# Progress counters on the sync, vector and GpSimd queues, and a reworked start of the GpSimd block that fills the cleared and constant buffers

A Trainium2 kernel in raw Bass, reviewed for correctness before it was run.

## The reference

~~~python
import numpy as np
import jax
import jax.numpy as jnp
def _softmax(x, axis=-1):
    return jax.nn.softmax(x, axis=axis)
def _gelu(x):
    return jax.nn.gelu(x, approximate=True)
def _silu(x):
    return jax.nn.silu(x)
def _sigmoid(x):
    return jax.nn.sigmoid(x)
def _layernorm(x, axis=-1, eps=1e-05):
    m = jnp.mean(x, axis=axis, keepdims=True)
    v = jnp.var(x, axis=axis, keepdims=True)
    return (x - m) / jnp.sqrt(v + eps)
def _scatter_add(tgt, idx, src, axis=0):
    return tgt.at[idx].add(src)
def _segment_sum(src, seg, n):
    return jax.ops.segment_sum(src, seg, n)
kernel_name = 'mk_adaln_d1_jaxref_r4_099fac'
def setup_inputs(seed: int=0):
    np.random.seed(seed)
    _w = jnp.asarray
    def _L0_attn_setup():
        import jax, jax.numpy as jnp
        import numpy as np
        H, DK, DV, M = (8, 64, 64, 8)
        def _l2norm(x, eps=1e-06):
            return x * jax.lax.rsqrt(jnp.sum(x * x, axis=-1, keepdims=True) + eps)
        def _rotary(x, cos, sin):
            d = x.shape[-1] // 2
            x1, x2 = (x[..., :d], x[..., d:])
            c = cos[:, None]
            s = sin[:, None]
            return jnp.concatenate([x1 * c + x2 * s, -x1 * s + x2 * c], axis=-1)
        key = jax.random.key(seed)
        ks = jax.random.split(key, 11)
        B, T, D = (2, 512, 256)
        w = lambda k, shape, s=0.02: jax.random.normal(k, shape, jnp.float32) * s
        return {'hidden_states': jax.random.normal(ks[0], (B, T, D), jnp.float32), 'Wq': w(ks[1], (D, H * DK)), 'Wk': w(ks[2], (D, H * DK)), 'Wv': w(ks[3], (D, H * DV)), 'Wbeta': w(ks[4], (D, H * M)), 'Wtg': w(ks[5], (D, H * M)), 'mode_logits': w(ks[6], (H, M), 0.1), 'log_decay': w(ks[7], (H, M), 0.1), 'omega_log_scale': w(ks[8], (H, M), 0.1), 'Wg': w(ks[9], (D, H * DV)), 'Wo': w(ks[10], (H * DV, D))}
    _L0_attn_in = _L0_attn_setup()
    def _L0_ffn_setup():
        import jax, jax.numpy as jnp
        import numpy as np
        E = 8
        K = 2
        CAP_FACTOR = 1.0
        key = jax.random.key(seed)
        ks = jax.random.split(key, 5)
        B, T, C, H = (4, 512, 256, 1024)
        x = jax.random.normal(ks[0], (B, T, C), dtype=jnp.float32)
        Wr = jax.random.normal(ks[1], (C, E), dtype=jnp.float32) * 0.02
        br = jnp.zeros((E,), jnp.float32)
        W1 = jax.random.normal(ks[2], (E, C, H), dtype=jnp.float32) * 0.02
        b1 = jnp.zeros((E, H), jnp.float32)
        W2 = jax.random.normal(ks[3], (E, H, C), dtype=jnp.float32) * 0.02
        b2 = jnp.zeros((E, C), jnp.float32)
        return {'x': x, 'Wr': Wr, 'br': br, 'W1': W1, 'b1': b1, 'W2': W2, 'b2': b2}
    _L0_ffn_in = _L0_ffn_setup()
    _L0_c = _w((lambda *s: np.random.randn(*s).astype(np.float32) * 0.05)(1, 256))
    _L0_wmod = _w((lambda *s: np.random.randn(*s).astype(np.float32) * 0.05)(256, 6 * 256) * 256 ** (-0.5))
    _d = {'L0_attn_hidden_states': _L0_attn_in['hidden_states'], 'L0_attn_Wq': _L0_attn_in['Wq'], 'L0_attn_Wk': _L0_attn_in['Wk'], 'L0_attn_Wv': _L0_attn_in['Wv'], 'L0_attn_Wbeta': _L0_attn_in['Wbeta'], 'L0_attn_Wtg': _L0_attn_in['Wtg'], 'L0_attn_mode_logits': _L0_attn_in['mode_logits'], 'L0_attn_log_decay': _L0_attn_in['log_decay'], 'L0_attn_omega_log_scale': _L0_attn_in['omega_log_scale'], 'L0_attn_Wg': _L0_attn_in['Wg'], 'L0_attn_Wo': _L0_attn_in['Wo'], 'L0_ffn_Wr': _L0_ffn_in['Wr'], 'L0_ffn_br': _L0_ffn_in['br'], 'L0_ffn_W1': _L0_ffn_in['W1'], 'L0_ffn_b1': _L0_ffn_in['b1'], 'L0_ffn_W2': _L0_ffn_in['W2'], 'L0_ffn_b2': _L0_ffn_in['b2'], 'L0_c': _L0_c, 'L0_wmod': _L0_wmod}
    _x0 = _d['L0_attn_hidden_states']
    _d['L0_attn_hidden_states'] = jax.random.normal(jax.random.fold_in(jax.random.key(seed), 1), (1, 4096, 256), dtype=_x0.dtype)
    del _x0
    return _d
def reference(L0_attn_hidden_states, L0_attn_Wq, L0_attn_Wk, L0_attn_Wv, L0_attn_Wbeta, L0_attn_Wtg, L0_attn_mode_logits, L0_attn_log_decay, L0_attn_omega_log_scale, L0_attn_Wg, L0_attn_Wo, L0_ffn_Wr, L0_ffn_br, L0_ffn_W1, L0_ffn_b1, L0_ffn_W2, L0_ffn_b2, L0_c, L0_wmod):
    def _L0_attn_ref(hidden_states, Wq, Wk, Wv, Wbeta, Wtg, mode_logits, log_decay, omega_log_scale, Wg, Wo):
        import jax, jax.numpy as jnp
        import numpy as np
        H, DK, DV, M = (8, 64, 64, 8)
        def _l2norm(x, eps=1e-06):
            return x * jax.lax.rsqrt(jnp.sum(x * x, axis=-1, keepdims=True) + eps)
        def _rotary(x, cos, sin):
            d = x.shape[-1] // 2
            x1, x2 = (x[..., :d], x[..., d:])
            c = cos[:, None]
            s = sin[:, None]
            return jnp.concatenate([x1 * c + x2 * s, -x1 * s + x2 * c], axis=-1)
        x = hidden_states
        B, T, D = x.shape
        q = (x @ Wq).reshape(B, T, H, DK)
        k = (x @ Wk).reshape(B, T, H, DK)
        v = (x @ Wv).reshape(B, T, H, DV)
        beta = jax.nn.sigmoid((x @ Wbeta).reshape(B, T, H, M))
        tg = jax.nn.sigmoid((x @ Wtg).reshape(B, T, H, M))
        pair = jnp.arange(0, DK, 2, dtype=jnp.float32)
        inv_freq = 1.0 / 10000.0 ** (pair / DK)
        omega_scale = jnp.exp(omega_log_scale)
        pos = jnp.arange(T, dtype=jnp.float32)
        angles = pos[:, None, None, None] * omega_scale[None, :, :, None] * inv_freq
        cos = jnp.transpose(jnp.cos(angles), (2, 0, 1, 3))
        sin = jnp.transpose(jnp.sin(angles), (2, 0, 1, 3))
        scale = DK ** (-0.5)
        qr = _l2norm(_rotary(q, cos, sin)) * scale
        kr = _l2norm(_rotary(k, cos, sin))
        rho = jnp.exp(-jax.nn.softplus(log_decay))
        g = jnp.log(jnp.clip(tg * rho, 1e-06))
        qt = jnp.transpose(qr, (2, 0, 1, 3, 4))
        kt = jnp.transpose(kr, (2, 0, 1, 3, 4))
        vt = jnp.transpose(v, (1, 0, 2, 3))
        gt = jnp.transpose(g, (1, 3, 0, 2))
        bt = jnp.transpose(beta, (1, 3, 0, 2))
        def step(S, inp):
            q_t, k_t, v_t, b_g, b_beta = inp
            S = S * jnp.exp(b_g)[..., None, None]
            kv = jnp.einsum('mbhk,mbhkv->mbhv', k_t, S)
            dv = (v_t[None] - kv) * b_beta[..., None]
            S = S + k_t[..., :, None] * dv[..., None, :]
            o_t = jnp.einsum('mbhk,mbhkv->mbhv', q_t, S)
            return (S, o_t)
        S0 = jnp.zeros((M, B, H, DK, DV), jnp.float32)
        _, ys = jax.lax.scan(step, S0, (qt, kt, vt, gt, bt))
        mode_w = jax.nn.softmax(mode_logits, axis=-1)
        o = jnp.einsum('tmbhv,hm->bthv', ys, mode_w)
        gate = jax.nn.sigmoid((x @ Wg).reshape(B, T, H, DV))
        o = o * gate
        return o.reshape(B, T, H * DV) @ Wo
    def _L0_ffn_ref(x, Wr, br, W1, b1, W2, b2):
        import jax, jax.numpy as jnp
        import numpy as np
        E = 8
        K = 2
        CAP_FACTOR = 1.0
        B, T, C = x.shape
        N = B * T
        xf = x.reshape(N, C)
        logits = xf @ Wr + br
        topv, topi = jax.lax.top_k(logits, K)
        gates = jax.nn.softmax(topv, axis=-1)
        rw = jnp.zeros((N, E), xf.dtype).at[jnp.arange(N)[:, None], topi].set(gates)
        cap = int(N * K / E * CAP_FACTOR)
        sel = jax.nn.one_hot(topi, E, dtype=jnp.int32).sum(1)
        rank = jnp.cumsum(sel, axis=0) - sel
        keep = (sel > 0) & (rank < cap)
        tok = jnp.broadcast_to(jnp.arange(N, dtype=jnp.int32)[:, None], (N, E))
        eid = jnp.broadcast_to(jnp.arange(E, dtype=jnp.int32)[None, :], (N, E))
        rank_c = jnp.where(keep, rank, cap)
        buf = jnp.full((E, cap), N, dtype=jnp.int32)
        buf = buf.at[eid, rank_c].set(tok, mode='drop')
        xpad = jnp.concatenate([xf, jnp.zeros((1, C), xf.dtype)], axis=0)
        xg = xpad[buf]
        h = jax.nn.gelu(jnp.einsum('ecd,edh->ech', xg, W1) + b1[:, None, :], approximate=False)
        out = jnp.einsum('ech,ehd->ecd', h, W2) + b2[:, None, :]
        rw_pad = jnp.concatenate([rw, jnp.zeros((1, E), rw.dtype)], axis=0)
        w = rw_pad[buf, jnp.arange(E, dtype=jnp.int32)[:, None]]
        weighted = out * w[..., None]
        final = jnp.zeros((N + 1, C), xf.dtype).at[buf.reshape(-1)].add(weighted.reshape(-1, C))
        return final[:N].reshape(B, T, C)
    x = L0_attn_hidden_states
    mod = (_silu(L0_c) @ L0_wmod).reshape(L0_c.shape[0], 6, 1, -1)
    sa, ca, ga, sb, cb, gb = (mod[:, 0], mod[:, 1], mod[:, 2], mod[:, 3], mod[:, 4], mod[:, 5])
    ga = (2 * (ga >= 0) - 1) * jnp.maximum(jnp.abs(ga), 0.25)
    gb = (2 * (gb >= 0) - 1) * jnp.maximum(jnp.abs(gb), 0.25)
    h = _layernorm(x, axis=-1) * (1 + ca) + sa
    x = x + ga * _L0_attn_ref(h, L0_attn_Wq, L0_attn_Wk, L0_attn_Wv, L0_attn_Wbeta, L0_attn_Wtg, L0_attn_mode_logits, L0_attn_log_decay, L0_attn_omega_log_scale, L0_attn_Wg, L0_attn_Wo)
    h = _layernorm(x, axis=-1) * (1 + cb) + sb
    x = x + gb * _L0_ffn_ref(h, L0_ffn_Wr, L0_ffn_br, L0_ffn_W1, L0_ffn_b1, L0_ffn_W2, L0_ffn_b2)
    return x
_drawn_inputs = setup_inputs
def setup_inputs(seed=0):
    import zlib
    import numpy as np
    out = dict(_drawn_inputs(seed))
    spreads = {'L0_ffn_br': (0.0, 0.397), 'L0_ffn_b1': (0.0, 0.8), 'L0_ffn_b2': (0.0, 0.524)}
    factors = {'L0_attn_Wq': 8.0,
     'L0_attn_Wk': 8.0,
     'L0_attn_Wv': 8.0,
     'L0_attn_Wbeta': 28.67,
     'L0_attn_Wtg': 138.896,
     'L0_attn_mode_logits': 40.135,
     'L0_attn_log_decay': 198.831,
     'L0_attn_omega_log_scale': 200.0,
     'L0_attn_Wg': 22.264,
     'L0_attn_Wo': 8.0,
     'L0_ffn_Wr': 2.831,
     'L0_ffn_W1': 3.363,
     'L0_ffn_W2': 3.141}
    for name, (base, spread) in spreads.items():
        noise = np.random.default_rng([zlib.crc32(name.encode()), seed]).standard_normal(out[name].shape)
        drawn = base * np.exp(spread * noise) if base else spread * noise
        out[name] = jnp.asarray(drawn.astype(out[name].dtype))
    for name, factor in factors.items():
        out[name] = (out[name] * factor).astype(out[name].dtype)
    return out
~~~

## The kernel before

This version passed the check below.

Parts that the change does not touch are left out, as marked.

~~~python
import math
from contextlib import ExitStack
import numpy as np
import concourse.bass as bass
from concourse import mybir
F32 = mybir.dt.float32
I32 = mybir.dt.int32
U32 = mybir.dt.uint32
ALU = mybir.AluOpType
ACT = mybir.ActivationFunctionType
AX = mybir.AxisListType.X
P = 128
T = 4096
D = 256
KC = D // P
H, M, DK = 8, 8, 64
FR = DK // 2
C = 32
NT = T // P
NC = P // C
Q = 16
HQ = Q // 2
HH = H // 2
E, HID, TOPK = 8, 1024, 2
CAP = T * TOPK // E
TB = 512
LOG_LO, LOG_HI = -80, 80
NE1 = LOG_HI - LOG_LO + 1
NE2 = 65
NEXP = 254
# ... lines 31 to 33 left out
TWO_PI = 6.2831845
def shape_constants():
# ... lines 36 to 41 left out
    restart = np.tile((np.arange(P) % C != 0).astype(f), (P, 1))
# ... lines 43 to 80 left out
    mat = np.concatenate([np.eye(P, dtype=f), neg, restart, of_mode, of_quad, before,
                          inv[np.arange(P) % FR][:, None],
                          np.tile(np.arange(P, dtype=f) - P, (P, 1)),
                          np.tile(np.arange(E, dtype=f), (P, 1)), np.tile(np.arange(E, dtype=f) * CAP, (P, 1)),
                          (E * CAP + k[:, None] + T * np.arange(TOPK)[None, :]).astype(f)], 1)
    return np.ascontiguousarray(mat), exps.reshape(1, -1), turns.reshape(1, -1)
def build(nc, x_in, Wq, Wk, Wv, Wbeta, Wtg, mode_logits, log_decay, omega_log, Wg, Wo,
# ... lines 88 to 90 left out
    x1_dram = nc.dram_tensor("x1_after_attention", (T, D), F32, kind="Internal").ap()
    slots_dram = nc.dram_tensor("expert_rows", (2 * E * CAP, D), F32, kind="Internal").ap()
    y_dram = nc.dram_tensor("expert_outputs", (E * CAP, D), F32, kind="Internal").ap()
    outer = ExitStack()
    ctx = ExitStack()
    with outer, ctx:
        names = {}
        def sem(name):
            if name not in names:
                names[name] = outer.enter_context(nc.semaphore(name))
# ... lines 101 to 115 left out
        def raise_starts(eng, engine):
            for name, value in start[engine].items():
                eng.sem_inc(sem(name), value)
        def sbo(name, shape, dt=F32):
            return outer.enter_context(nc.sbuf_tensor(name, shape, dt))
        def sb(name, shape, dt=F32):
            return ctx.enter_context(nc.sbuf_tensor(name, shape, dt))
        banks = [outer.enter_context(nc.psum_tensor(f"bank{i}", [P, 512], F32)) for i in range(8)]
# ... lines 124 to 225 left out
        N_LOADS = 31
        ACT_USES = 22
        DVE_USES = 24
        CHAIN_V = 230
        CHAIN_G = 2 * 11 + 2
        block = ctx.enter_context(nc.Block())
        @block.sync
        def _(sp):
            raise_starts(sp, "sync")
            loads = [(cmat[:], const_mat),
                     (c_col, c_in.rearrange("a (k p) -> p (a k)", p=P)),
# ... lines 237 to 239 left out
                     (ld_col[0:H * M], log_decay.rearrange("h (m a) -> (h m) a", a=1)),
                     (exp_tab, const_exp.rearrange("a n -> (a n)").partition_broadcast(P)),
                     (turn_tab.rearrange("p k e -> p (k e)"), const_turn.rearrange("a n -> (a n)").partition_broadcast(P)),
                     (wv_sb[:], Wv.rearrange("(k p) n -> p k n", p=P)),
                     (wg_sb[:], Wg.rearrange("(k p) n -> p k n", p=P)),
                     (wgb_sb[:, :, 0, :], Wtg.rearrange("(k p) n -> p k n", p=P)),
                     (wgb_sb[:, :, 1, :], Wbeta.rearrange("(k p) n -> p k n", p=P)),
                     (wr_sb[:], Wr.rearrange("(k p) n -> p k n", p=P)),
                     (br_row[:], br.partition_broadcast(P)),
                     (wo_sb[:], Wo.rearrange("(k p) n -> p k n", p=P))]
            for m in range(4):
                loads += [(w_sb[:, k, :, m, :], w[k * P:k * P + P].rearrange("p (a f) -> p a f", f=FR))
                          for w_sb, w in ((wq_sb, Wq), (wk_sb, Wk)) for k in range(KC)]
            assert len(loads) == N_LOADS
            for dst, src in loads:
                sp.dma_start(dst, src, allow_slow_non_contiguous=True).then_inc(sem("weights_in"), 16)
            sp.wait_ge(sem("setup_done"), 1)
            zero_row = ke[:].rearrange("p r c q j -> p (r c q j)")[:, 0:2048]
            sp.dma_start(slots_dram[0:E * CAP, :].rearrange("(a p g) d -> p a (g d)", p=P, g=8),
                         zero_row.unsqueeze(1).broadcast_to([P, 8, 2048])).then_inc(sem("slots_cleared"), 16)
            sp.wait_ge(sem("slots_cleared"), 16)
            sp.sem_inc(sem("zero_read"), 1)
            with sp.Fori(0, NT) as n:
                sp.wait_ge(sem("x_used"), since("x_used", n))
                sp.dma_start(xt[:], x2d[bass.ds(n * P, P), :]).then_inc(sem("x_in"), 16)
                sp.wait_ge(sem("xn2_ready"), since("xn2_ready", n))
                sp.dma_start(xr[:], x2d[bass.ds(n * P, P), :]).then_inc(sem("xr_in"), 16)
                sp.wait_ge(sem("x1_ready"), n + 1)
                sp.dma_start(x1_dram[bass.ds(n * P, P), :], xr[:]).then_inc(sem("x1_out"), 16)
                sp.wait_ge(sem("x1_out"), 16 * (n + 1))
        @block.tensor
        def _(pe):
            raise_starts(pe, "tensor")
            pe.wait_ge(sem("weights_in"), 16 * N_LOADS)
            pe.wait_ge(sem("silu_ready"), 1)
            for i, part in enumerate((0, 1, 3, 4)):
                for f in range(KC):
                    for k in range(KC):
                        mm = pe.matmul(bank_act[0][:, i * KC + f:i * KC + f + 1],
                                       wmod_sb[:, k, part * D + f * P:part * D + f * P + P],
                                       silu_c[:, k:k + 1], start=(k == 0), stop=(k == KC - 1))
            for i, part in enumerate((2, 5)):
                for k in range(KC):
                    mm = pe.matmul(bank_dve[0][:, i * D:i * D + D], silu_c[:, k:k + 1].broadcast_to([P, P]),
                                   wmod_sb[:, k, part * D:part * D + D], start=(k == 0), stop=(k == KC - 1))
            mm.then_inc(sem("mod_ready"), 1)
            pe.wait_ge(sem("mod_used"), 1)
            pe.wait_ge(sem("setup_done"), 1)
            pe.wait_ge(sem("cleared"), 1)
            with pe.Fori(0, NT) as n:
                na = [0]
                nd = [0]
                def to_act(emit):
                    k = na[0]
                    pe.wait_ge(sem(f"act_bank_free{k % 2}"), since(f"act_bank_free{k % 2}", n * (ACT_USES // 2) + k // 2))
                    emit(bank_act[k % 2]).then_inc(sem("act_bank_full"), 1)
                    na[0] += 1
                def to_dve(emit):
                    k = nd[0]
                    pe.wait_ge(sem(f"dve_bank_free{k % 2}"), since(f"dve_bank_free{k % 2}", n * (DVE_USES // 2) + k // 2))
                    emit(bank_dve[k % 2]).then_inc(sem("dve_bank_full"), 1)
# ... lines 301 to 439 left out
        def _(act):
# ... lines 441 to 445 left out
            act.activation(w_row[:], bcast64[:, 1, :], ACT.Exp).then_inc(sem("mode_exp"), 1)
            act.wait_ge(sem("setup_done"), 1)
            act.wait_ge(sem("cleared"), 1)
            act.wait_ge(sem("zero_read"), 1)
            with act.Fori(0, NT) as n:
# ... lines 451 to 457 left out
                def inc(name):
                    act.sem_inc(sem(name), 1)
                act.wait_ge(sem("var_ready"), n + 1)
                act.activation(stat[:, 8:9], stat[:, 7:8], ACT.Sqrt, bias=eps_ln[:]).then_inc(sem("std_ready"), 1)
# ... lines 462 to 536 left out
        def _(dve):
# ... lines 538 to 643 left out
            look_up(acc, turn_tab[:, 0], [turn_tab[:, 1 + i] for i in range(6)], [turn[:, i, :] for i in range(6)], NEXP)
            lp(dve.reciprocal(er, acc))
            tt2(omega[:], omega[:], er, ALU.mult)
            lp(dve.tensor_copy(pos[:], pos0))
            lp(dve.memset(state[:], 0.0))
            lp(dve.memset(ke[:], 0.0))
            lp(dve.memset(count[:], 0.0))
            lp(dve.tensor_copy(expert_id[:], cmat[:, o_id:o_id + 2 * E].rearrange("p (a e) -> p a e", a=2)))
            lp(dve.tensor_copy(dropped_at[:], cmat[:, o_id + 2 * E:o_id + 2 * E + 2]))
            lp(dve.memset(ew[:], 0.0))
            vec(dve.memset(quarter[:], 0.25), "setup_done", 1)
            dve.wait_ge(sem("cleared"), 1)
            with dve.Fori(0, NT) as n:
                nd = [0]
                nch = [0]
                TOTAL = CHAIN_V
                def ln(ins):
                    nch[0] += 1
                    ins.then_inc(sem("v_chain"), 1)
                    dve.wait_ge(sem("v_chain"), n * TOTAL + nch[0])
                def full():
                    dve.wait_ge(sem("dve_bank_full"), n * DVE_USES + nd[0] + 1)
                    return bank_dve[nd[0] % 2]
                def free(ins):
                    k = nd[0]
                    ins.then_inc(sem(f"dve_bank_free{k % 2}"), 1)
                    dve.wait_ge(sem(f"dve_bank_free{k % 2}"), since(f"dve_bank_free{k % 2}", n * (DVE_USES // 2) + k // 2 + 1))
                    nd[0] += 1
                dve.wait_ge(sem("x_in"), 16 * n + 16)
                ln(dve.bn_stats(stat[:, 0:6], xt[:]))
                vec(dve.bn_aggr(stat[:, 6:8], stat[:, 0:6]), "var_ready", n + 1)
                ln(dve.tensor_scalar(pos[:], pos[:], float(P), None, ALU.add))
                dve.wait_ge(sem("std_ready"), n + 1)
                ln(dve.reciprocal(stat[:, 9:10], stat[:, 8:9]))
                dve.wait_ge(sem("rows_sent"), since("rows_sent", n))
                vec(dve.tensor_scalar(xn[:], xt[:], stat[:, 6:7], stat[:, 9:10], ALU.subtract, ALU.mult), "x_used", n + 1)
                dve.sem_inc(sem("xn_ready"), 1)
                dve.wait_ge(sem("sg_ready"), n + 1)
                dve.wait_ge(sem("rho_ready"), 1)
                ln(dve.tensor_copy(gb[64:128, :], sg[64:128, :]))
                vec(dve.tensor_scalar(sg[0:64, :], sg[0:64, :], rho[0:64], 1e-6, ALU.mult, ALU.max), "tg_clipped", n + 1)
                dve.wait_ge(sem("g_ready"), n + 1)
                vec(dve.tensor_tensor_scan(gb[0:64, :], restart[0:64, :], gb[0:64, :], 0.0, ALU.mult, ALU.add), "g_summed", n + 1)
                vec(dve.tensor_tensor(xg[:], gb[:].rearrange("p (c j) -> p c j", c=NC).unsqueeze(2).broadcast_to([P, NC, 4, C]),
                                      of_mode.unsqueeze(1).unsqueeze(3).broadcast_to([P, NC, 4, C]), ALU.mult), "spread_ready", n + 1)
                dve.wait_ge(sem("eg_raw"), n + 1)
                vec(dve.tensor_scalar(ew[0:64, :], ew[0:64, :], w_col[0:64], None, ALU.mult), "eg_ready", n + 1)
                for hh in range(2):
                    u = 2 * n + hh
                    q0 = hh * HQ
                    tm = [tmp[:, i].rearrange("p (q t) -> p q t", q=HQ) for i in range(4)]
                    def over_t(a):
                        return a.unsqueeze(2).broadcast_to([P, HQ, P])
                    om = over_t(omega[:, q0:q0 + HQ])
                    if hh == 1:
                        dve.wait_ge(sem("q_rotated"), since("q_rotated", u))
                    else:
                        dve.wait_ge(sem("q_rotated"), since("q_rotated", u))
                    ln(dve.tensor_tensor(tm[0], pos[:].unsqueeze(1).broadcast_to([P, HQ, P]), om, ALU.mult))
                    ln(dve.tensor_scalar(tm[0], tm[0], inv_freq, None, ALU.mult))
                    ln(dve.tensor_scalar(tm[1], tm[0], ROUND11, -ROUND11, ALU.add, ALU.add))
# ... lines 705 to 722 left out
                    if hh == 0:
                        b = full()
                        dve.wait_ge(sem("ks_full"), since("ks_full", 8 * n))
                        free(dve.tensor_copy(col[:].rearrange("p c a q -> p (c a q)"), b[:, 0:NC * 2 * Q]))
                        dve.sem_inc(sem("col_ready"), 1)
                    for b4 in range(2):
                        b = full()
# ... lines 730 to 762 left out
                    for b4 in range(2):
# ... lines 764 to 767 left out
                        free(dve.tensor_tensor(qg[:, 1, s4], kq[:, 1, s4, 1, :], bv, ALU.mult))
                    dve.sem_inc(sem("qg_ready"), 1)
                    dve.wait_ge(sem("pw_ready"), since("pw_ready", u))
                    for c in range(NC):
# ... lines 772 to 774 left out
                        free(dve.tensor_tensor(pw[:, c], bv[:, :, 1, :], dec[:, :, c, :], ALU.mult))
                    dve.sem_inc(sem("pw_raw"), 1)
                    dve.wait_ge(sem("identity_set"), u + 1)
                    ln(dve.transpose(a_prob, at.rearrange("p c q i -> p i (c q)")))
# ... lines 779 to 787 left out
                    for c in range(NC):
# ... lines 789 to 793 left out
                        dve.wait_ge(sem("ks_full"), since("ks_full", uc + 1))
                        ksv = bank_ks[:].rearrange("p (q v) -> p q v", q=HQ)
                        ln(dve.tensor_tensor(rhs[:], ksv, eg_col[:, c, q0:q0 + HQ].unsqueeze(2).broadcast_to([P, HQ, DK]), ALU.mult))
                        vv = v_sb[:, c, :].rearrange("p (h v) -> p h v", h=HH).unsqueeze(2).broadcast_to([P, HH, 2, DK])
                        vec(dve.tensor_tensor(rhs[:].rearrange("p (h g) v -> p h g v", g=2), vv,
                                              rhs[:].rearrange("p (h g) v -> p h g v", g=2), ALU.subtract), "rhs_ready", uc + 1)
                        dve.wait_ge(sem("dv_ready"), since("dv_ready", uc + 1))
                        vec(dve.tensor_tensor(dvs, dv[:], dec[:, :, c, C - 1:C].broadcast_to([P, HQ, DK]), ALU.mult), "dvs_ready", uc + 1)
                        dve.wait_ge(sem("out_full"), since("out_full", uc + 1))
                        if c == 0:
                            dve.wait_ge(sem("gateT_ready"), n + 1)
                        ov = bank_ks[:, 0:2 * C].rearrange("p (a i) -> p a i", a=2)
                        ins = dve.tensor_tensor(outT[:, 2 * hh:2 * hh + 2, c * C:c * C + C], ov,
                                                gateT[:, 2 * hh:2 * hh + 2, c * C:c * C + C], ALU.mult)
                        vec(ins, "out_taken", uc + 1)
                        dve.sem_inc(sem("outT_ready"), 1)
                        dve.wait_ge(sem("upd_full"), since("upd_full", uc + 1))
                        for q in range(HQ):
                            sv = state[:, q0 + q].rearrange("p r v -> p (r v)")
                            ins = dve.scalar_tensor_tensor(sv, sv, gc_end[:, q, c:c + 1],
                                                           bank_upd[q // 4][:, (q % 4) * P:(q % 4) * P + P], ALU.mult, ALU.add)
                            if q < HQ - 1:
                                ins.then_inc(sem("state_part"), 1)
                        vec(ins, "state_ready", uc + 1)
                        dve.wait_ge(sem("state_part"), (HQ - 1) * (uc + 1))
                b = full()
                dve.wait_ge(sem("xr_in"), 16 * n + 16)
                free(dve.tensor_tensor(xr[:], b[:, 0:D], xr[:], ALU.add))
                dve.sem_inc(sem("x1_ready"), 1)
                ln(dve.bn_stats(stat[:, 0:6], xr[:]))
                vec(dve.bn_aggr(stat[:, 6:8], stat[:, 0:6]), "var2_ready", n + 1)
                dve.wait_ge(sem("std2_ready"), n + 1)
                ln(dve.reciprocal(stat[:, 9:10], stat[:, 8:9]))
                dve.wait_ge(sem("hT_ready"), KC * n + KC)
                vec(dve.tensor_scalar(xn[:], xr[:], stat[:, 6:7], stat[:, 9:10], ALU.subtract, ALU.mult), "xn2_ready", n + 1)
                b = full()
                free(dve.tensor_tensor(lg[:], b[:, 0:E], br_row[:], ALU.add))
                ln(dve.max(top[:], lg[:]))
                ln(dve.max_index(top_i[:], top[:], lg[:]))
                ln(dve.tensor_copy(top_f[:], top_i[:]))
                for k in range(TOPK):
                    ln(dve.tensor_scalar(chosen[:, k, :], expert_id[:, 0, :], top_f[:, k:k + 1], None, ALU.is_equal))
                vec(dve.tensor_tensor(chosen[:, 2, :], chosen[:, 0, :], chosen[:, 1, :], ALU.add), "chosen_ready", n + 1)
                vec(dve.tensor_tensor(rt[:, 0, 0:1], top[:, 1:2], top[:, 0:1], ALU.subtract), "gap_ready", n + 1)
                b = full()
                ln(dve.tensor_tensor(rank[:, 0, :], b[:, 0:E], count[:], ALU.add))
                free(dve.tensor_tensor(count[:], b[:, E:2 * E], count[:], ALU.add))
                ln(dve.tensor_tensor(rank[:, 1, :], rank[:, 0, :], expert_id[:, 1, :], ALU.add))
                for k in range(TOPK):
                    for i in range(2):
                        ln(dve.tensor_tensor(junk[:], rank[:, i, :], chosen[:, k, :], ALU.mult))
                        ln(dve.tensor_reduce(rt[:, 2 + i, k:k + 1], junk[:], AX, ALU.add))
                ln(dve.tensor_scalar(rt[:, 4, :], rt[:, 2, :], float(CAP), None, ALU.is_lt))
                ln(dve.tensor_tensor(rt[:, 5, :], rt[:, 3, :], rt[:, 4, :], ALU.mult))
                ln(dve.tensor_copy(gather_at[:, bass.ds(n, 1), :].rearrange("p a k -> p (a k)"), rt[:, 5, :]))
                ln(dve.tensor_tensor(rt[:, 6, :], dropped_at[:], rt[:, 4, :], ALU.mult))
                ln(dve.tensor_tensor(rt[:, 6, :], dropped_at[:], rt[:, 6, :], ALU.subtract))
                ln(dve.tensor_tensor(rt[:, 6, :], rt[:, 6, :], rt[:, 5, :], ALU.add))
                ln(dve.tensor_scalar(dropped_at[:], dropped_at[:], float(P), None, ALU.add))
                dve.wait_ge(sem("rows_sent"), since("rows_sent", n))
                vec(dve.tensor_copy(scatter_at[:], rt[:, 6, :]), "slots_ready", n + 1)
                dve.wait_ge(sem("gap_exp"), n + 1)
                ln(dve.tensor_scalar(rt[:, 7, 0:1], rt[:, 1, 0:1], 1.0, None, ALU.add))
                ln(dve.reciprocal(rt[:, 8, 0:1], rt[:, 7, 0:1]))
                ln(dve.tensor_tensor(rt[:, 8, 1:2], rt[:, 8, 0:1], rt[:, 1, 0:1], ALU.mult))
                ln(dve.tensor_tensor(gate_w[:, bass.ds(n, 1), :].rearrange("p a k -> p (a k)"), rt[:, 8, :], rt[:, 4, :], ALU.mult))
                assert nd[0] == DVE_USES
                assert nch[0] == TOTAL, nch[0]
        @block.gpsimd
        def _(pool):
            raise_starts(pool, "gpsimd")
            def vec(ins, name, value):
                ins.then_inc(sem(name), 1)
                pool.wait_ge(sem(name), since(name, value))
            pool.wait_ge(sem("setup_done"), 1)
            vec(pool.memset(kte[:], 0.0), "clear_step", 1)
            vec(pool.memset(te[:], 0.0), "clear_step", 2)
            vec(pool.memset(ones[:], 1.0), "clear_step", 3)
            for i in range(4):
                vec(pool.tensor_copy(select[32 * i:32 * i + 32].rearrange("p q (m j) -> p (q m) j", j=C),
                                     ident[32 * i:32 * i + 32, 32 * i:32 * i + 32].unsqueeze(2).broadcast_to([32, 4 * HQ, C])),
                    "clear_step", 4 + i)
            pool.sem_inc(sem("cleared"), 1)
            with pool.Fori(0, NT) as n:
                nch = [0]
                TOTAL = CHAIN_G
                def ln(ins):
                    nch[0] += 1
                    ins.then_inc(sem("g_chain"), 1)
                    pool.wait_ge(sem("g_chain"), n * TOTAL + nch[0])
                pool.wait_ge(sem("hT_ready"), KC * n + KC)
                for k in range(KC):
                    ins = pool.tensor_copy(hT4[:, k], hT[:, k].rearrange("p (c j) -> p c j", c=NC).unsqueeze(2).broadcast_to([P, NC, 4, C]))
                    ln(ins)
                pool.sem_inc(sem("hT4_ready"), 1)
                for hh in range(2):
                    u = 2 * n + hh
                    q0 = hh * HQ
                    tm = [tmp[:, i].rearrange("p (q t) -> p q t", q=HQ) for i in range(4)]
                    def over_t(a):
                        return a.unsqueeze(2).broadcast_to([P, HQ, P])
                    kap = [over_t(turn[:, i, q0:q0 + HQ]) for i in range(6)]
                    pool.wait_ge(sem("raw_ready"), u + 1)
                    pool.wait_ge(sem("rn_root"), since("rn_root", u))
                    pool.wait_ge(sem("upd_full"), since("upd_full", 4 * u))
                    vec(pool.tensor_tensor(sq, raw[:], raw[:], ALU.mult), "squares_ready", u + 1)
                    pool.wait_ge(sem("parts_ready"), u + 1)
                    lo = qg[:, 0]
                    pool.wait_ge(sem("rn_root"), since("rn_root", u + 1))
                    ln(pool.tensor_tensor(lo, tm[1], kap[1], ALU.mult))
                    ln(pool.tensor_tensor(qg[:, 1], tm[2], kap[3], ALU.mult))
                    ln(pool.tensor_tensor(lo, lo, qg[:, 1], ALU.add))
                    ln(pool.tensor_tensor(qg[:, 1], tm[0], kap[5], ALU.mult))
                    vec(pool.tensor_tensor(lo, lo, qg[:, 1], ALU.add), "low_turns", u + 1)
                    pool.wait_ge(sem("rn_ready"), u + 1)
                    ln(pool.tensor_tensor(raw[:, :, 2:4, :], raw[:, :, 2:4, :], rn[:, 1].unsqueeze(2).broadcast_to([P, HH, 2, P]), ALU.mult))
                    pool.wait_ge(sem("cos_ready"), u + 1)
                    pool.wait_ge(sem("turns_ready"), u + 1)
                    x1 = raw[:, :, 2, :].unsqueeze(2).broadcast_to([P, HH, 2, P])
                    x2 = raw[:, :, 3, :].unsqueeze(2).broadcast_to([P, HH, 2, P])
                    co = cos_t[:].rearrange("p (h g) t -> p h g t", g=2)
                    si = sin_t[:].rearrange("p (h g) t -> p h g t", g=2)
                    r2 = tmp[:, 2].rearrange("p (h g t) -> p h g t", h=HH, g=2)
                    r3 = tmp[:, 3].rearrange("p (h g t) -> p h g t", h=HH, g=2)
                    ln(pool.tensor_tensor(r2, x1, co, ALU.mult))
                    ln(pool.tensor_tensor(r3, x2, si, ALU.mult))
                    ln(pool.tensor_tensor(kq[:, 0, :, 1, :], tm[2], tm[3], ALU.add))
                    ln(pool.tensor_tensor(r2, x2, co, ALU.mult))
                    ln(pool.tensor_tensor(r3, x1, si, ALU.mult))
                    vec(pool.tensor_tensor(kq[:, 1, :, 1, :], tm[2], tm[3], ALU.subtract), "q_rotated", u + 1)
                    pool.wait_ge(sem("k_rotated"), since("k_rotated", u + 1))
                    ln(pool.memset(t_prob, 0.0))
                    vec(pool.memset(t_prob.rearrange("p i j -> p (i j)")[:, 0:C * C:C + 1], 1.0), "identity_set", u + 1)
                    pool.wait_ge(sem("pw_raw"), u + 1)
                    vec(pool.tensor_tensor(pw[:], pw[:], w_quad[:, q0:q0 + HQ].unsqueeze(1).unsqueeze(3).broadcast_to([P, NC, HQ, C]), ALU.mult), "pw_ready", u + 1)
                    pool.wait_ge(sem("tt_raw"), since("tt_raw", u + 1))
                    vec(pool.tensor_tensor(tt[:], tt[:], col[:, :, 1, q0:q0 + HQ].unsqueeze(3).broadcast_to([P, NC, HQ, C]), ALU.mult), "tt_ready", u + 1)
                pool.wait_ge(sem("slots_ready"), n + 1)
                pool.wait_ge(sem("slots_cleared"), 16)
                for k in range(TOPK):
                    pool.indirect_dma_start(out=slots_dram, out_offset=bass.IndirectOffsetOnAxis(ap=scatter_at[:, k:k + 1], axis=0),
                                            in_=xn[:], in_offset=None).then_inc(sem("scattered"), 16)
                pool.wait_ge(sem("scattered"), 32 * (n + 1))
                pool.sem_inc(sem("rows_sent"), 1)
                assert nch[0] == TOTAL, nch[0]
        ctx.close()
        ctx2 = outer.enter_context(ExitStack())
        def sb2(name, shape, dt=F32):
            return ctx2.enter_context(nc.sbuf_tensor(name, shape, dt))
        NB = CAP // TB
        TT_ = TB // P
        NHT = HID // P
        w1_sb = sb2("w1_sb", [P, 2, KC, HID])
        w2_sb = sb2("w2_sb", [P, 2, NHT, D])
        b1_sb = sb2("b1_sb", [P, E, NHT])
        b2_row = sb2("b2_row", [P, E, D])
        xrows = sb2("xrows", [P, 2, TT_, D])
        xT = sb2("xT", [P, 2, KC, TB])
        hid = sb2("hid", [P, 2, NHT, TB])
        yrow = sb2("yrow", [P, 2, TT_, D])
        b1_e = sb2("b1_e", [P, 2, NHT])
        b1_in = sb2("b1_in", [E * NHT, P])
        N_MM1 = NHT
        NBLK = 2 * NB
        bank_t = banks[0:2]
        bank_h = banks[2:6]
        bank_y = banks[6:8]
        block2 = ctx2.enter_context(nc.Block())
        @block2.sync
        def _(sp):
            sp.dma_start(b1_in[:], b1.rearrange("e (a p) -> (e a) p", p=P)).then_inc(sem("b1_in"), 16)
            sp.dma_start(b2_row[:].rearrange("p e d -> p (e d)"), b2.rearrange("e d -> (e d)").partition_broadcast(P)).then_inc(sem("b2_in"), 16)
            with sp.Fori(0, E // 2) as i:
                for e2 in range(2):
                    sp.wait_ge(sem(f"w_used{e2}"), since(f"w_used{e2}", i))
                    sp.dma_start(w1_sb[:, e2], W1[bass.ds(2 * i + e2, 1)].rearrange("e (k p) n -> p (e k) n", p=P)).then_inc(sem(f"w_in{e2}"), 16)
                    sp.dma_start(w2_sb[:, e2], W2[bass.ds(2 * i + e2, 1)].rearrange("e (k p) n -> p (e k) n", p=P)).then_inc(sem(f"w_in{e2}"), 16)
                    for nb in range(NB):
                        k = e2 * NB + nb
                        sp.wait_ge(sem(f"rows_turned{k % 2}"), since(f"rows_turned{k % 2}", 2 * i + k // 2))
                        sp.dma_start(xrows[:, k % 2], slots_dram[bass.ds((2 * i + e2) * CAP + nb * TB, TB), :].rearrange("(a p) d -> p a d", p=P)
                                     ).then_inc(sem(f"rows_in{k % 2}"), 16)
        @block2.gpsimd
        def _(pool):
            with pool.Fori(0, E // 2) as i:
                for k in range(NBLK):
# ... lines 980 to 982 left out
                    pool.wait_ge(sem("y_out"), 16 * (i * NBLK + k + 1))
                    pool.sem_inc(sem(f"y_stored{k % 2}"), 1)
        @block2.tensor
        def _(pe):
# ... lines 987 to 989 left out
            with pe.Fori(0, E // 2) as i:
# ... lines 991 to 998 left out
                for k in range(NBLK):
# ... lines 1000 to 1021 left out
                    if k % NB == NB - 1:
                        pe.wait_ge(sem("y_full"), (j + 1) * TT_)
                        pe.sem_inc(sem(f"w_used{e2}"), 1)
        @block2.scalar
        def _(act):
# ... lines 1027 to 1046 left out
                        act.wait_ge(sem("hid_full"), j * NHT + ht + 1)
                        act.activation(hid[:, k % 2, ht, :], bank_h[ht % 4][:, :], ACT.Gelu,
                                       bias=b1_e[:, e2, ht:ht + 1]).then_inc(sem(f"hid_ready{ht % 4}"), 1)
        @block2.vector
        def _(dve):
            dve.wait_ge(sem("b2_in"), 16)
            with dve.Fori(0, E // 2) as i:
                for k in range(NBLK):
                    j = i * NBLK + k
                    for t in range(TT_):
                        if t == 0:
                            dve.wait_ge(sem(f"y_stored{k % 2}"), since(f"y_stored{k % 2}", 2 * i + k // 2))
                        dve.wait_ge(sem("y_full"), j * TT_ + t + 1)
                        dve.tensor_tensor(yrow[:, k % 2, t, :], bank_y[t % 2][:, 0:D],
                                          b2_row[:, bass.ds(2 * i + k // NB, 1), :].rearrange("p a d -> p (a d)"), ALU.add
                                          ).then_inc(sem(f"y_free{t % 2}"), 1)
                        dve.wait_ge(sem(f"y_free{t % 2}"), since(f"y_free{t % 2}", 2 * j + t // 2 + 1))
                        dve.sem_inc(sem("y_ready"), 1)
        ctx2.close()
        ctx3 = outer.enter_context(ExitStack())
        G = 4
        y1 = ctx3.enter_context(nc.sbuf_tensor("y1", [P, G, TOPK, D], F32))
        xo = ctx3.enter_context(nc.sbuf_tensor("xo", [P, G, D], F32))
        at_i = ctx3.enter_context(nc.sbuf_tensor("at_i", [P, G, TOPK], U32))
        gw = ctx3.enter_context(nc.sbuf_tensor("gw", [P, G, TOPK], F32))
        block3 = ctx3.enter_context(nc.Block())
        @block3.gpsimd
        def _(pool):
            with pool.Fori(0, NT // G) as i:
                pool.wait_ge(sem("combined"), since("combined", G * i))
                pool.tensor_copy(at_i[:], gather_at[:, bass.ds(i * G, G), :]).then_inc(sem("at_ready"), 1)
                pool.wait_ge(sem("at_ready"), i + 1)
                for g in range(G):
                    for k in range(TOPK):
                        pool.indirect_dma_start(out=y1[:, g, k, :], out_offset=None, in_=y_dram,
                                                in_offset=bass.IndirectOffsetOnAxis(ap=at_i[:, g, k:k + 1], axis=0)).then_inc(sem(f"y_back{g}"), 16)
        @block3.sync
        def _(sp):
            with sp.Fori(0, NT // G) as i:
                for g in range(G):
                    sp.dma_start(xo[:, g], x1_dram[bass.ds((i * G + g) * P, P), :]).then_inc(sem(f"xo_in{g}"), 16)
                for g in range(G):
                    sp.wait_ge(sem("combined"), since("combined", G * i + g + 1))
                    sp.dma_start(out2d[bass.ds((i * G + g) * P, P), :], xo[:, g]).then_inc(sem("stored"), 16)
                sp.wait_ge(sem("stored"), 16 * G * (i + 1))
        @block3.vector
        def _(dve):
            def step(ins, count):
                ins.then_inc(sem("mix_step"), 1)
                dve.wait_ge(sem("mix_step"), count)
            with dve.Fori(0, NT // G) as i:
                step(dve.tensor_copy(gw[:], gate_w[:, bass.ds(i * G, G), :]), i * (1 + 3 * G) + 1)
                for g in range(G):
                    s0 = i * (1 + 3 * G) + 1 + 3 * g
                    dve.wait_ge(sem(f"y_back{g}"), 32 * (i + 1))
                    step(dve.tensor_scalar(y1[:, g, 0, :], y1[:, g, 0, :], gw[:, g, 0:1], None, ALU.mult), s0 + 1)
                    step(dve.scalar_tensor_tensor(y1[:, g, 0, :], y1[:, g, 1, :], gw[:, g, 1:2], y1[:, g, 0, :], ALU.mult, ALU.add), s0 + 2)
                    step(dve.tensor_tensor(y1[:, g, 0, :], y1[:, g, 0, :], gate_row[:, 1], ALU.mult), s0 + 3)
                    dve.wait_ge(sem(f"xo_in{g}"), 16 * (i + 1))
                    dve.tensor_tensor(xo[:, g], xo[:, g], y1[:, g, 0, :], ALU.add).then_inc(sem("combined"), 1)
                    dve.wait_ge(sem("combined"), since("combined", G * i + g + 1))
        ctx3.close()
_INS = ['L0_attn_hidden_states', 'L0_attn_Wq', 'L0_attn_Wk', 'L0_attn_Wv', 'L0_attn_Wbeta', 'L0_attn_Wtg',
        'L0_attn_mode_logits', 'L0_attn_log_decay', 'L0_attn_omega_log_scale', 'L0_attn_Wg', 'L0_attn_Wo',
        'L0_ffn_Wr', 'L0_ffn_br', 'L0_ffn_W1', 'L0_ffn_b1', 'L0_ffn_W2', 'L0_ffn_b2', 'L0_c', 'L0_wmod']
def kernel(**inputs):
    import numpy as _np
    import concourse.bacc as _bacc
    from concourse import mybir as _mybir
    from concourse.bass_utils import run_bass_kernel_spmd as _run
    nc = _bacc.Bacc("TRN2", target_bir_lowering=False, num_devices=1)
    arrays, args = {}, []
    for name in _INS:
        arrays[f"in_{name}_dram"] = _np.ascontiguousarray(inputs[name])
    for name, a in zip(("mat", "exp", "turn"), shape_constants()):
        arrays[f"const_{name}_dram"] = a
    for name, a in arrays.items():
        args.append(nc.dram_tensor(name, a.shape, _mybir.dt.from_np(a.dtype), kind="ExternalInput").ap())
    args.append(nc.dram_tensor("out_0_dram", (1, T, D), F32, kind="ExternalOutput").ap())
# ... lines 1126 to 1129 left out
~~~

## The change

The change adds three monotone counters, `sp_held`, `dve_held` and `pool_held`, and bumps them next to selected stores, statistics, top-k, memset, copy and indirect-DMA instructions, so that the progress of each queue can be read off. At the head of the first GpSimd block the counter takes the place of the wait on `setup_done`. GpSimd can then clear `kte`, `te` and `ones` and build `select` while the vector engine is still in its setup phase. The arithmetic and the tile loops stay as they were.

~~~diff
--- before.py
+++ after.py
@@ -266,8 +266,9 @@
                 sp.dma_start(xr[:], x2d[bass.ds(n * P, P), :]).then_inc(sem("xr_in"), 16)
                 sp.wait_ge(sem("x1_ready"), n + 1)
                 sp.dma_start(x1_dram[bass.ds(n * P, P), :], xr[:]).then_inc(sem("x1_out"), 16)
                 sp.wait_ge(sem("x1_out"), 16 * (n + 1))
+                sp.sem_inc(sem("sp_held"), 1)
         @block.tensor
         def _(pe):
             raise_starts(pe, "tensor")
             pe.wait_ge(sem("weights_in"), 16 * N_LOADS)
@@ -670,8 +671,9 @@
                     dve.wait_ge(sem(f"dve_bank_free{k % 2}"), since(f"dve_bank_free{k % 2}", n * (DVE_USES // 2) + k // 2 + 1))
                     nd[0] += 1
                 dve.wait_ge(sem("x_in"), 16 * n + 16)
                 ln(dve.bn_stats(stat[:, 0:6], xt[:]))
+                dve.sem_inc(sem("dve_held"), 1)
                 vec(dve.bn_aggr(stat[:, 6:8], stat[:, 0:6]), "var_ready", n + 1)
                 ln(dve.tensor_scalar(pos[:], pos[:], float(P), None, ALU.add))
                 dve.wait_ge(sem("std_ready"), n + 1)
                 ln(dve.reciprocal(stat[:, 9:10], stat[:, 8:9]))
@@ -820,16 +822,19 @@
                 dve.wait_ge(sem("xr_in"), 16 * n + 16)
                 free(dve.tensor_tensor(xr[:], b[:, 0:D], xr[:], ALU.add))
                 dve.sem_inc(sem("x1_ready"), 1)
                 ln(dve.bn_stats(stat[:, 0:6], xr[:]))
+                dve.sem_inc(sem("dve_held"), 1)
                 vec(dve.bn_aggr(stat[:, 6:8], stat[:, 0:6]), "var2_ready", n + 1)
                 dve.wait_ge(sem("std2_ready"), n + 1)
                 ln(dve.reciprocal(stat[:, 9:10], stat[:, 8:9]))
                 dve.wait_ge(sem("hT_ready"), KC * n + KC)
                 vec(dve.tensor_scalar(xn[:], xr[:], stat[:, 6:7], stat[:, 9:10], ALU.subtract, ALU.mult), "xn2_ready", n + 1)
                 b = full()
                 free(dve.tensor_tensor(lg[:], b[:, 0:E], br_row[:], ALU.add))
+                dve.sem_inc(sem("dve_held"), 1)
                 ln(dve.max(top[:], lg[:]))
+                dve.sem_inc(sem("dve_held"), 1)
                 ln(dve.max_index(top_i[:], top[:], lg[:]))
                 ln(dve.tensor_copy(top_f[:], top_i[:]))
                 for k in range(TOPK):
                     ln(dve.tensor_scalar(chosen[:, k, :], expert_id[:, 0, :], top_f[:, k:k + 1], None, ALU.is_equal))
@@ -864,9 +869,9 @@
             raise_starts(pool, "gpsimd")
             def vec(ins, name, value):
                 ins.then_inc(sem(name), 1)
                 pool.wait_ge(sem(name), since(name, value))
-            pool.wait_ge(sem("setup_done"), 1)
+            pool.sem_inc(sem("pool_held"), 1)
             vec(pool.memset(kte[:], 0.0), "clear_step", 1)
             vec(pool.memset(te[:], 0.0), "clear_step", 2)
             vec(pool.memset(ones[:], 1.0), "clear_step", 3)
             for i in range(4):
@@ -882,8 +887,9 @@
                     ins.then_inc(sem("g_chain"), 1)
                     pool.wait_ge(sem("g_chain"), n * TOTAL + nch[0])
                 pool.wait_ge(sem("hT_ready"), KC * n + KC)
                 for k in range(KC):
+                    pool.sem_inc(sem("pool_held"), 1)
                     ins = pool.tensor_copy(hT4[:, k], hT[:, k].rearrange("p (c j) -> p c j", c=NC).unsqueeze(2).broadcast_to([P, NC, 4, C]))
                     ln(ins)
                 pool.sem_inc(sem("hT4_ready"), 1)
                 for hh in range(2):
@@ -921,17 +927,20 @@
                     ln(pool.tensor_tensor(r2, x2, co, ALU.mult))
                     ln(pool.tensor_tensor(r3, x1, si, ALU.mult))
                     vec(pool.tensor_tensor(kq[:, 1, :, 1, :], tm[2], tm[3], ALU.subtract), "q_rotated", u + 1)
                     pool.wait_ge(sem("k_rotated"), since("k_rotated", u + 1))
+                    pool.sem_inc(sem("pool_held"), 1)
                     ln(pool.memset(t_prob, 0.0))
+                    pool.sem_inc(sem("pool_held"), 1)
                     vec(pool.memset(t_prob.rearrange("p i j -> p (i j)")[:, 0:C * C:C + 1], 1.0), "identity_set", u + 1)
                     pool.wait_ge(sem("pw_raw"), u + 1)
                     vec(pool.tensor_tensor(pw[:], pw[:], w_quad[:, q0:q0 + HQ].unsqueeze(1).unsqueeze(3).broadcast_to([P, NC, HQ, C]), ALU.mult), "pw_ready", u + 1)
                     pool.wait_ge(sem("tt_raw"), since("tt_raw", u + 1))
                     vec(pool.tensor_tensor(tt[:], tt[:], col[:, :, 1, q0:q0 + HQ].unsqueeze(3).broadcast_to([P, NC, HQ, C]), ALU.mult), "tt_ready", u + 1)
                 pool.wait_ge(sem("slots_ready"), n + 1)
                 pool.wait_ge(sem("slots_cleared"), 16)
                 for k in range(TOPK):
+                    pool.sem_inc(sem("pool_held"), 1)
                     pool.indirect_dma_start(out=slots_dram, out_offset=bass.IndirectOffsetOnAxis(ap=scatter_at[:, k:k + 1], axis=0),
                                             in_=xn[:], in_offset=None).then_inc(sem("scattered"), 16)
                 pool.wait_ge(sem("scattered"), 32 * (n + 1))
                 pool.sem_inc(sem("rows_sent"), 1)
@@ -1073,12 +1082,14 @@
         @block3.gpsimd
         def _(pool):
             with pool.Fori(0, NT // G) as i:
                 pool.wait_ge(sem("combined"), since("combined", G * i))
+                pool.sem_inc(sem("pool_held"), 1)
                 pool.tensor_copy(at_i[:], gather_at[:, bass.ds(i * G, G), :]).then_inc(sem("at_ready"), 1)
                 pool.wait_ge(sem("at_ready"), i + 1)
                 for g in range(G):
                     for k in range(TOPK):
+                        pool.sem_inc(sem("pool_held"), 1)
                         pool.indirect_dma_start(out=y1[:, g, k, :], out_offset=None, in_=y_dram,
                                                 in_offset=bass.IndirectOffsetOnAxis(ap=at_i[:, g, k:k + 1], axis=0)).then_inc(sem(f"y_back{g}"), 16)
         @block3.sync
         def _(sp):
@@ -1088,8 +1099,9 @@
                 for g in range(G):
                     sp.wait_ge(sem("combined"), since("combined", G * i + g + 1))
                     sp.dma_start(out2d[bass.ds((i * G + g) * P, P), :], xo[:, g]).then_inc(sem("stored"), 16)
                 sp.wait_ge(sem("stored"), 16 * G * (i + 1))
+                sp.sem_inc(sem("sp_held"), 1)
         @block3.vector
         def _(dve):
             def step(ins, count):
                 ins.then_inc(sem("mix_step"), 1)
~~~

## The check

The check is the build for the chip, then a run in the instruction-level simulator with its race detector on. The run must end, and the outputs must be finite and agree with the reference within bounds. The ways it can end:

A. it passes
B. a data race: two accesses to the same memory (SBUF, PSUM or DRAM) that nothing orders, a PSUM bank conflict among them
C. a semaphore race: a wait that different increments can meet, or an increment or clear that is not ordered with a wait and can change what the wait sees
D. deadlock or hang: instructions wait on each other for ever, whether the build finds the cycle, the simulator stops, or the run times out
E. NaN or inf turns up in an output or on the way
F. wrong values: finite, but they differ from the reference by more than the check allows
G. a read of memory that was never written or still holds another tile's data, or an access out of bounds
H. the build refuses the kernel: no space, an operand or instruction that the hardware rules do not allow, or a check of the builder such as low-precision accumulation
I. the chip stops the program with an error

## The review, before the run

**Added increments.** `sp_held`, `dve_held` and `pool_held` are raised by one engine each, and no `wait_ge` shown names them.
- `sp_held` ends at 32 + 8 = 40.
- `dve_held` ends at 4 × 32 = 128.
- `pool_held` ends at 1 + 32 × (2 + 2·2 + 2) + 8 × (1 + 8) = 329. `v_chain` already reaches 230 × 32 = 7360, so range is no concern.
- The visible code names a little over a hundred semaphores, so three more should fit.

The increments sit outside `ln`, `vec` and `free`. `nch`, `CHAIN_V = 230`, `CHAIN_G = 24` and `DVE_USES = 24` therefore still match their asserts. No existing increment moves to another instruction, and no wait inside any loop is lost. These lines cannot cause a deadlock or a semaphore race.

**The one wait that went away.** `pool.wait_ge(sem("setup_done"), 1)` became `pool.sem_inc(sem("pool_held"), 1)`. An increment holds nothing back. The Trainium skill's "Trainium Architecture — The Big Picture" says the engines run in parallel and synchronize only through semaphores, so what the old wait covered must be found.

**What follows it on GpSimd.** Three memsets (`kte`, `te`, `ones`) come first, then four copies into `select` from `ident[32 * i:32 * i + 32, 32 * i:32 * i + 32]`. Each is chained only to `clear_step`, which GpSimd itself raises.

**Who writes `ident`.** Its definition is in the omitted lines. The first block of `const_mat` is `np.eye(P)`, and other constants such as `expert_id` are read from slices of `cmat`, so `ident` is almost certainly `cmat[:, 0:P]`. The sync queue loads `cmat` with `(cmat[:], const_mat)`, counted by `weights_in`.

GpSimd never waits on `weights_in`. Its only path to that DMA was `setup_done`, which the vector engine raises at the end of its setup (`vec(dve.memset(quarter[:], 0.25), "setup_done", 1)`), after it has used the loaded constants. `raise_starts(pool, "gpsimd")` only increments. After the change nothing orders the DMA write of `cmat` before the four GpSimd reads.

**Does timing hide it?** Three memsets precede the first read and may take longer than the roughly 2 µs of the first DMA, so the bytes may already be there. That does not create an order, and a detector that follows semaphores still sees an unordered write and read. If the read came first, it would read bytes of `cmat` that the load had not yet written.

**The memset targets.** `exp_tab` and `turn_tab` are used without `[:]` (`turn_tab.rearrange(...)`), so they look like views into larger buffers that setup borrows. If either lies in `kte` or `te`, the early memset also races with the table DMA and with the `look_up` reads. The omitted allocation lines leave this open, and it would be a second conflict of the same kind.

**Later ordering.**
- ACT and PE still wait for both `setup_done` and `cleared`. DVE raises `setup_done` itself and then waits for `cleared`. Readers of `select`, `ones`, `kte` and `te` are ordered after GpSimd's writes.
- Inside its loop GpSimd first waits on `hT_ready`. That depends on ACT and DVE work after setup, so loop reads of `turn` and `w_quad` remain ordered after setup's writes.
- The scatter still waits on `slots_ready` and `slots_cleared`. `zero_row` is still read after `setup_done` on sync.

**Other classes.** No shape, dtype, PSUM bank or formula changes. The second block is untouched and the third gains only counters, so the build should accept it and the run should not hang.

**Least trusted place.** The head of the GpSimd block, at the `select` copies from `ident`, which are no longer ordered after the load of `cmat`. The likely first report is a data race between the DMA write and the GpSimd read, or between setup's scratch and the memsets. An unwritten or NaN read is the alternative if the simulator stops on the value first.

Chances: A 4%, B 79%, C 1%, D 1%, E 5%, F 3%, G 6%, H 1%, I 0%.

Forecast: B

## The result

The version failed with a data race.

~~~text
RaceCondition: Single-core race (core 0)
READ(cmat) without proper synchronization with prior op WRITE(cmat) that updates weights_in to 16, but this READ only waited on weights_in >= 0. The prior op is SDMA packets on HWDGE queue of SP (qSPDynamicHW) engines 0,1,2,3,4,5,6,7,8,9,10,11,12,13,14,15 (#0 on engine 0).
Prior Instruction I-52 :  SP DMACopy out=[dt.float32@cmat_set:[[599, 128], [1, 599]]] in=[dt.float32@const_mat_dram_set:[[599, 128], [1, 599]]] queue=qSPDynamicHW mode=Copy oob_is_err=True cce_op=AluOpType.bypass single_packet=False ant_dge_precooked=True  update:S[weights_in]+=16
Current Instruction I-3235 :  PL TensorCopy wait:S[clear_step]>=3 out=[dt.float32@select_set:[[1024, 32], [1, 1024]]] in=[dt.float32@cmat_set:[[599, 32], [1, 32], [0, 32]]]  update:S[clear_step]++1
Prior Instruction Traceback:
  File
~~~

## The repair

A later version passed the same check. Against the failing version:

~~~diff
--- before.py
+++ after.py
@@ -864,19 +864,19 @@
                 ln(dve.tensor_tensor(gate_w[:, bass.ds(n, 1), :].rearrange("p a k -> p (a k)"), rt[:, 8, :], rt[:, 4, :], ALU.mult))
                 assert nd[0] == DVE_USES
                 assert nch[0] == TOTAL, nch[0]
         @block.gpsimd
         def _(pool):
             raise_starts(pool, "gpsimd")
             def vec(ins, name, value):
                 ins.then_inc(sem(name), 1)
                 pool.wait_ge(sem(name), since(name, value))
-            pool.sem_inc(sem("pool_held"), 1)
+            pool.wait_ge(sem("setup_done"), 1)
             vec(pool.memset(kte[:], 0.0), "clear_step", 1)
             vec(pool.memset(te[:], 0.0), "clear_step", 2)
             vec(pool.memset(ones[:], 1.0), "clear_step", 3)
             for i in range(4):
                 vec(pool.tensor_copy(select[32 * i:32 * i + 32].rearrange("p q (m j) -> p (q m) j", j=C),
                                      ident[32 * i:32 * i + 32, 32 * i:32 * i + 32].unsqueeze(2).broadcast_to([32, 4 * HQ, C])),
                     "clear_step", 4 + i)
             pool.sem_inc(sem("cleared"), 1)
             with pool.Fori(0, NT) as n:
~~~

## Why

**The fault.** The change replaced `pool.wait_ge(sem("setup_done"), 1)` at the head of the first GpSimd block with `pool.sem_inc(sem("pool_held"), 1)`. An increment makes nobody wait. Ahead of the `select` copies, the removed line was the only printed wait that held GpSimd back until the constants had been loaded.

The sync queue issues the load `(cmat[:], const_mat)` first in `loads`. Each load raises `weights_in` by 16, so this one takes it from 0 to 16, as the message says. All 31 loads take it to 16 × 31 = 496, the value that the tensor engine waits for.

GpSimd has no wait on `weights_in` anywhere in the printed block. Its order after the load came indirectly: the vector engine raises `setup_done` at the end of a setup that uses the loaded constants, and GpSimd waited for `setup_done`. The vector engine's own wait on the loads is in lines left out above. That it exists is inferred from the version before, which passed.

**How the message arises.** Without the wait, GpSimd runs its three memsets of `kte`, `te` and `ones`. Their `vec` calls bring `clear_step` to 1, 2 and 3. The next instruction is the `select` copy with `i = 0`, and the message shows it: `PL TensorCopy wait:S[clear_step]>=3`, writing `select` and reading `cmat` with pattern `[[599, 32], [1, 32], [0, 32]]`.

The zero step is the `broadcast_to([32, 4 * HQ, C])`. The source shows that `ident` is a view of `cmat`. `clear_step` is raised in this stretch by GpSimd's own instructions, so waiting for it says nothing about a DMA. The detector therefore reports that the read "only waited on weights_in >= 0". The other three `select` copies read other blocks of `ident` with the same lack of order, but the run stopped at the first.

**The repair.** One line changes. The increment at the head of the block goes and the wait on `setup_done` returns. This is a cure and not a way to quiet the check: the path from the `cmat` load, through the vector engine's setup, to the GpSimd copies is there again, for all four copies.

All the other increments of `sp_held`, `dve_held` and `pool_held` stay in the version that passed. They have nothing to do with the fault. Removing the head's `pool_held` increment is not what helps either, since no printed wait names that counter; it only stood where the wait belonged.

**What is not settled.**
- Whether the early memsets of `kte` and `te` were a second race. The tables `exp_tab` and `turn_tab` may be views into larger buffers, but their allocation is left out. The run reported no conflict at the memsets before it stopped, yet a conflicting access could have come later.
- Whether the bytes of `cmat` had arrived in simulated time when the copy read them. The report concerns missing order and gives no value.
- Whether a direct wait in front of the `select` copies for `weights_in` at 496 would do. It would order the copies after the `cmat` load, but would leave the memsets free to run during setup. Not run.

## On a chip

Yes, it could do harm: the Trainium skill's "Trainium Architecture — The Big Picture" says that engines run in parallel and synchronize only through semaphores, and its "DMA: Bandwidth & Descriptors" says that data is known to have landed only once the full completion increment has arrived. If the copies ran before the load landed, `select` would hold whatever was in `cmat` and later results could be wrong; if the three memsets took long enough, the values would come out right by timing alone. Nothing shown measures which would happen.

## The review in hindsight

The forecast and the cause were both right. The deciding step was to ask what the removed wait had covered beyond its name: "GpSimd never waits on `weights_in`. Its only path to that DMA was `setup_done`". Before that the review had followed the next GpSimd reads to `ident`, and had inferred from `np.eye(P)` at the front of `const_mat` that `ident` is a slice of `cmat`. The message confirms this with `in=[dt.float32@cmat_set...`.

It also refused to let the memsets' duration count as an order, which kept the race ahead of an unwritten read or wrong values. Its clearing of the remaining increments is borne out, since they are all still in the version that passed.

The possible overlap of the memsets with the lookup tables was rightly marked as open, and the run does not decide it. No real flaw shows in the argument.

## What to carry to other kernels

When a wait is removed or replaced, list everything it ordered, including what it carried through another engine: here `setup_done` also stood for the completion of the constant loads. Then take each later read and write on that queue, past the next wait on another engine too unless that wait is shown to carry the same order, resolve view names such as `ident` to their buffer, and find the wait that covers that buffer's earlier writers and, for a write, its earlier readers. A chain on a semaphore that one engine alone raises and waits on does not order that engine's accesses after the work of a DMA or another engine, and an increment put where a wait stood holds nothing back on its own queue.
